# A change to a kernel

A Trainium2 kernel in raw Bass. Each change is traced through the code before it is run; then its result is given, and at the end why.

## The inputs

The reference program's inputs, by name, type and shape:

~~~text
L0_attn_x: float32 [2, 1024, 128]
L0_attn_Wq: float32 [128, 1024]
L0_attn_Wkv: float32 [128, 2048]
L0_attn_Wo: float32 [1024, 128]
L0_attn_bo: float32 [128]
L0_attn_rel_emb: float32 [32, 16]
L0_ffn_gate_w: float32 [8, 128]
L0_ffn_w1: float32 [8, 128, 256]
L0_ffn_w2: float32 [8, 256, 128]
L0_ffn_w3: float32 [8, 128, 256]
L1_attn_ln_gamma: float32 [128]
L1_attn_ln_beta: float32 [128]
L1_attn_light_qkv_w: float32 [128, 1536]
L1_attn_light_out_w: float32 [512, 128]
L1_attn_q_route_tok: float32 [128]
L1_attn_kv_route_tok: float32 [128]
L1_attn_heavy_gamma: float32 [128]
L1_attn_heavy_q_w: float32 [128, 512]
L1_attn_heavy_kv_w: float32 [8, 128, 128]
L1_attn_heavy_null_kv: float32 [2, 8, 64]
L1_attn_heavy_out_w: float32 [512, 128]
L1_attn_null_q_token: float32 [128]
L1_ffn_w_gate: float32 [352, 128]
L1_ffn_w_up: float32 [352, 128]
L1_ffn_w_down: float32 [128, 352]
~~~

## The kernel

This version passes the check below. Parts that the changes do not touch are left out, as marked.

~~~python
import math
from contextlib import ExitStack
import concourse.bass as bass
from concourse import mybir
FP32 = mybir.dt.float32
FP16 = mybir.dt.float16
I32 = mybir.dt.int32
ALU = mybir.AluOpType
ACT = mybir.ActivationFunctionType
AX = mybir.AxisListType
ds = bass.ds
P = 128
BATCH, SEQ, DIM = 2, 1024, 128
TOKENS = BATCH * SEQ
TILES = TOKENS // P
TPB = SEQ // P
BANK = 512
# ... lines 18 to 23 left out
L1_HEADS, L1_PAIRS = 8, 4
WINDOW = 64
MASKED = -1e30
SLOTS = 128
ROPE = DH // 2
# ... lines 29 to 31 left out
    row = vec[ds(head, 1), 0:TABLE_W]
# ... lines 33 to 37 left out
    def sync(self, sp):
        pass
    def gpsimd(self, pool):
        pass
    def tensor(self, pe):
        pass
# ... lines 44 to 47 left out
    def vector(self, dve):
        pass
class Constants(Beside):
    def __init__(self, nc, S, held, x, rel_emb, bucket_onehot):
        self.S, self.x, self.rel_emb, self.bucket_onehot = S, x, rel_emb, bucket_onehot
        sem = nc.alloc_semaphore
# ... lines 54 to 60 left out
    def sync(self, sp):
        for b in range(BATCH):
            sp.dma_start(self.S.X[:, b * TPB:(b + 1) * TPB, :],
                         self.x[b, :, :].rearrange("(i p) d -> p i d", p=P)).then_inc(self.got_x[b], 16)
        sp.dma_start(self.onehot[:, :], self.bucket_onehot).then_inc(self.got_emb, 16)
        sp.dma_start(self.emb[:, :], self.rel_emb).then_inc(self.got_emb, 16)
        sp.wait_ge(self.vec_copied, 4)
        sp.dma_start(self.S.bias_vec, self.bias_row[:, :]).then_inc(self.vec_stored, 16)
        sp.wait_ge(self.vec_stored, 16)
    def gpsimd(self, pool):
        ident = self.S.ident
        pool.memset(ident[:, :], 0.0).then_inc(self.ident_zeroed, 1)
        pool.wait_ge(self.ident_zeroed, 1)
        pool.affine_select(out=ident[:, :], in_=ident[:, :], compare_op=ALU.not_equal, fill=1.0,
                           base=0, pattern=[[-1, P]], channel_multiplier=1).then_inc(self.ident_ready, 1)
    def tensor(self, pe):
        pe.wait_ge(self.got_emb, 32)
        for c in range(4):
            pe.matmul(self.bias_ps[:, c, :], self.emb[:, :], self.onehot[:, c * BANK:(c + 1) * BANK],
                      start=True, stop=True).then_inc(self.vec_ready, 1)
        pe.wait_ge(self.ident_ready, 1)
    def before_group(self, dve, g):
        dve.wait_ge(self.got_x[4 * g // TPB], 16)
    def vector(self, dve):
        for c in range(4):
            dve.wait_ge(self.vec_ready, c + 1)
            dve.tensor_copy(self.bias_row[:, c * BANK:(c + 1) * BANK], self.bias_ps[:, c, :]).then_inc(self.vec_copied, 1)
def chunks(tensor):
    return [tensor[:, g * BANK:(g + 1) * BANK] for g in range(TOKENS // BANK)]
def normalize(nc, S, name, out_T=None, gamma=None, beta=None, src=None, dst=None, beside=None):
    src = S.X if src is None else src
    dst = S.XN if dst is None else dst
    stats_done, aggregated, eps_added, rooted, inverted, normed, turned, copied = S.norm_sems
    calls, turned_calls = S.norm_calls
    S.norm_calls = (calls + 1, turned_calls + (out_T is not None))
# ... lines 96 to 103 left out
        ps = held.enter_context(nc.psum_tensor(f"{name}_ps", [P, 4, BANK], FP32))
        other = beside(held) if beside is not None else Beside()
        block = held.enter_context(nc.Block())
        @block.sync
        def _(sp):
            other.sync(sp)
        @block.gpsimd
        def _(pool):
            other.gpsimd(pool)
# ... lines 113 to 139 left out
        def _(act):
            for g in range(groups):
                tiles = slice(PER * g, PER * g + PER)
                act.wait_ge(eps_added, groups * calls + g + 1)
                act.activation(std[:, tiles], var[:, tiles], ACT.Sqrt).then_inc(rooted, 1)
            other.scalar(act)
            if out_T is not None:
                for g in range(groups):
                    act.wait_ge(turned, TILES * turned_calls + PER * (g + 1))
                    cols = out_T[g]
                    if gamma is None:
                        act.activation(cols, ps[:, g, :], ACT.Copy).then_inc(copied, 1)
                    else:
                        act.activation(cols, ps[:, g, :], ACT.Identity, bias=beta, scale=gamma).then_inc(copied, 1)
        @block.tensor
        def _(pe):
            other.tensor(pe)
            if out_T is not None:
                for i in range(TILES):
                    pe.wait_ge(normed, TILES * calls + i + 1)
                    pe.transpose(ps[:, i // PER, (i % PER) * P:(i % PER + 1) * P], dst[:, i, :],
                                 S.ident[:, :]).then_inc(turned, 1)
# ... lines 162 to 175 left out
    sem = nc.alloc_semaphore
# ... lines 177 to 206 left out
        block = held.enter_context(nc.Block())
# ... lines 208 to 404 left out
        def _(pool):
            pool.wait_ge(bo_in, 16)
            pool.tensor_tensor(S.X[:, :, :], S.X[:, :, :], bo_rows[:, None, :].broadcast_to([P, TILES, DIM]),
                               ALU.add).then_inc(bo_added, 1)
            for m in range(STEPS):
                for h in range(2):
                    pool.wait_ge(sums_inverted, 2 * m + h + 1)
                    pool.tensor_tensor(probs[:, m % RING, h, :], probs[:, m % RING, h, :],
                                       inv[:, m % RING, h:h + 1].broadcast_to([P, SEQ]), ALU.mult).then_inc(probs_scaled, 1)
# ... lines 414 to 471 left out
def experts(nc, S, w1, w2, w3):
# ... lines 473 to 475 left out
    sem = nc.alloc_semaphore
    logits_ready = sem("logits_ready")
    chain, shifted, exped, weights_ready = sem("router_chain"), sem("router_shifted"), sem("router_exp"), sem("router_done")
    w_in = [sem(f"expert_in{i}") for i in range(2)]
    hidden_ready, silu_done, gated = sem("hidden_ready"), sem("silu_done"), sem("hidden_gated")
    y_ready, added = sem("expert_out_ready"), sem("expert_added")
    with ExitStack() as held:
# ... lines 483 to 499 left out
        block = held.enter_context(nc.Block())
        @block.sync
        def _(sp):
            def load(e, parity):
                for n, w in enumerate((w1, w3)):
                    sp.dma_start(w13[:, parity, n, :], w[ds(e, 1), :, :].rearrange("e p n -> p (e n)")).then_inc(w_in[parity], 16)
                sp.dma_start(w2s[:, parity, :, :],
                             w2[ds(e, 1), :, :].rearrange("e (a p) n -> p (e a) n", p=P)).then_inc(w_in[parity], 16)
            load(0, 0)
            load(1, 1)
            with sp.Fori(0, EXPERTS // 2 - 1) as it:
                for parity in range(2):
                    sp.wait_ge(y_ready, CHUNKS * (2 * it + parity + 1))
                    load(2 * it + 2 + parity, parity)
# ... lines 514 to 552 left out
        def _(act):
            act.wait_ge(shifted, 1)
            act.activation(expd[:, :, :], shift[:, :, :], ACT.Exp).then_inc(exped, 1)
            def step(k, half):
                act.wait_ge(hidden_ready, HALVES * k + half + 1)
                if not (isinstance(k, int) and k == 0):
                    act.wait_ge(gated, HALVES * (k - 1) + half + 1)
                act.activation(silu[:, half, :], hidden_ps[:, half, 0, :], ACT.Silu).then_inc(silu_done, 1)
            def steps(k0):
                for j in range(PER_LOOP):
                    for half in range(HALVES):
                        step(k0 + j, half)
            steps(0)
            with act.Fori(1, EXPERTS // 2) as it:
                steps(PER_LOOP * it)
        @block.vector
        def _(dve):
            links = [0]
            def link(ins):
                links[0] += 1
                ins.then_inc(chain, 1)
                dve.wait_ge(chain, links[0])
# ... lines 575 to 599 left out
            def add(k, j, e):
# ... lines 601 to 603 left out
                for t in range(4):
                    i = 4 * (j % CHUNKS) + t
                    ins = dve.scalar_tensor_tensor(S.X[:, i, :], y_ps[:, j % 2, t * P:(t + 1) * P],
                                                   weight[:, i, ds(e, 1)], S.X[:, i, :], ALU.mult, ALU.add)
                ins.then_inc(added, 1)
            def steps(k0, e0, last_loop):
                for j in range(PER_LOOP):
# ... lines 611 to 613 left out
                    add(k0 + j, j, e0 + j // CHUNKS)
            gate(0, 0, 0)
            steps(0, 0, False)
# ... lines 617 to 623 stand in the diff
    PAD = WINDOW
    KW, PADDED = P + 2 * PAD, SEQ + 2 * PAD
# ... lines 626 to 628 left out
    LOOK, AHEAD, RING = 3, 2, 4
    PROJ = 4
    V_PARTS = [range(0, 2), range(2, 4), range(4, 6), range(6, VB)]
    NV = len(V_PARTS)
    sem = nc.alloc_semaphore
# ... lines 634 to 638 left out
    turned_ready, turned_copied = sem("l_turned"), sem("l_turned_copied")
# ... lines 640 to 645 stand in the diff
        qT = held.enter_context(nc.sbuf_tensor("l_qT", [P, 2, SEQ], FP32))
        kT = held.enter_context(nc.sbuf_tensor("l_kT", [P, 2, PADDED], FP32))
        v = held.enter_context(nc.sbuf_tensor("l_v", [P, 2, VB, P], FP32))
        neg = held.enter_context(nc.sbuf_tensor("l_neg", [P, RING, HP, 2, KW], FP32))
        neg_max = held.enter_context(nc.sbuf_tensor("l_neg_max", [P, RING, HP, 2], FP32))
        probs = held.enter_context(nc.sbuf_tensor("l_probs", [P, RING, HP, 2, KW], FP32))
# ... lines 652 to 661 left out
        block = held.enter_context(nc.Block())
# ... lines 663 to 671 left out
        def v_product(u, part):
# ... lines 673 to 678 stand in the diff
            sp.dma_start(R.score4[:, :], S.score_dram).then_inc(R.hops, 16)
            sp.dma_start(R.left[:, 0, :], S.score_dram).then_inc(R.hops, 16)
        @block.gpsimd
        def _(pool):
# ... lines 683 to 687 left out
            pool.affine_select(out=masks[:, :, :], in_=masks[:, :, :], compare_op=ALU.is_ge, fill=MASKED, base=0,
                               pattern=[[0, 3], [1, KW]], channel_multiplier=-1).then_inc(mask_link, 1)
            pool.wait_ge(mask_link, 1)
            pool.affine_select(out=masks[:, :, :], in_=masks[:, :, :], compare_op=ALU.is_ge, fill=MASKED,
                               base=2 * WINDOW, pattern=[[0, 3], [-1, KW]], channel_multiplier=1).then_inc(mask_link, 1)
# ... lines 693 to 699 stand in the diff
                pool.tensor_tensor(probs_n[:, s % RING, :, :, :].rearrange("p h t k -> p (h t) k"),
                                   probs[:, s % RING, :, :, :].rearrange("p h t k -> p (h t) k"),
                                   inv[:, s % RING, :, :].rearrange("p h t -> p (h t)")[:, :, None].broadcast_to([P, HP * 2, KW]),
                                   ALU.mult).then_inc(scaled, 1)
        @block.tensor
        def _(pe):
# ... lines 706 to 833 left out
            def link(ins):
                links[0] += 1
                ins.then_inc(R.chain, 1)
                dve.wait_ge(R.chain, links[0])
# ... lines 838 to 964 left out
        self.S = S
        self.out_ready, self.added = nc.alloc_semaphore("c_out_ready"), nc.alloc_semaphore("c_added")
        self.ps = held.enter_context(nc.psum_tensor("c_ps", [P, 4, BANK], FP32))
    def tensor(self, pe):
        for i in range(TILES):
            b, t = i // TPB, i % TPB
            pe.matmul(self.ps[:, i // 4, (i % 4) * P:(i % 4 + 1) * P], self.S.slotT[:, b, t * P:(t + 1) * P],
                      self.S.heavy[:, b, :], start=True, stop=True).then_inc(self.out_ready, 1)
    def before_group(self, dve, g):
        dve.wait_ge(self.out_ready, 4 * g + 4)
        rows = self.S.X[:, 4 * g:4 * g + 4, :].rearrange("p a b -> p (a b)")
        dve.tensor_tensor(rows, rows, self.ps[:, g, :], ALU.add).then_inc(self.added, 1)
        dve.wait_ge(self.added, g + 1)
class Route:
    ROWS, SUB = 4, 32
    ROUNDS = SLOTS // 8
    LOGK = math.log(SLOTS * 9.0 / 8.0)
    S_OUT, S_IN, SCORE_OUT, SCORE_IN, RANK_OUT, RANK_IN = 16, 48, 64, 96, 112, 144
    def __init__(self, nc, held):
        cur, self.temps = 4.0, []
        for _ in range(20):
# ... lines 986 to 988 left out
        sem = nc.alloc_semaphore
        self.hops, self.chain = sem("route_hops"), sem("route_chain")
# ... lines 991 to 994 left out
        def tensor(name, *shape):
            return held.enter_context(nc.sbuf_tensor(name, list(shape), FP32))
        self.s4, self.s = tensor("s4", self.ROWS, SEQ), tensor("s128", P, self.SUB)
# ... lines 998 to 1002 left out
        self.score4, self.left = tensor("score4", self.ROWS, SEQ), tensor("left4", self.ROWS, 2, SEQ)
# ... lines 1004 to 1009 stand in the diff
        self.S, self.a, self.gb = S, a, gb
        sem = nc.alloc_semaphore
# ... lines 1012 to 1019 left out
        R, S, a = self.S.route, self.S, self.a
# ... lines 1021 to 1034 left out
    def gpsimd(self, pool):
        R = self.S.route
# ... lines 1037 to 1041 left out
        pool.affine_select(out=R.own4[:, :], in_=R.own4[:, :], compare_op=ALU.is_ge, fill=0.0, base=0,
                           pattern=[[1, P]], channel_multiplier=-R.SUB).then_inc(self.own_link, 1)
        pool.wait_ge(self.own_link, 2)
        pool.affine_select(out=R.own4[:, :], in_=R.own4[:, :], compare_op=ALU.is_ge, fill=0.0, base=R.SUB - 1,
                           pattern=[[-1, P]], channel_multiplier=R.SUB).then_inc(R.own_ready, 1)
    def tensor(self, pe):
        R, S = self.S.route, self.S
        pe.wait_ge(self.tok_in, 32)
        for c in range(4):
            if c == 3:
                pe.wait_ge(self.s_copied, 1)
            pe.matmul(self.s_ps[:, c % 3, :], self.toks[:, :], S.XT[:, c * BANK:(c + 1) * BANK],
                      start=True, stop=True).then_inc(self.s_ready, 1)
        pe.wait_ge(R.own_ready, 1)
        pe.matmul(self.blocks_ps[:, 0:P], R.own4[:, :], R.own4[:, :], start=True, stop=True).then_inc(self.blocks_ready, 1)
    def vector(self, dve):
        R = self.S.route
        for c in range(4):
            dve.wait_ge(self.s_ready, c + 1)
            dve.tensor_copy(self.s_rows[:, c * BANK:(c + 1) * BANK], self.s_ps[:, c % 3, :]).then_inc(self.s_copied, 1)
        dve.wait_ge(self.blocks_ready, 1)
# ... lines 1063 to 1178 stand in the diff
    qk_turned, qk_copied = sem("h_qk_turned"), sem("h_qk_copied")
    s_ready, s_shifted, s_exp, p_ready = sem("h_scores"), sem("h_shifted"), sem("h_exp"), sem("h_probs")
# ... lines 1181 to 1186 stand in the diff
        wo = held.enter_context(nc.sbuf_tensor("h_wo", [P, L1_PAIRS, DIM], FP32))
        gamma = held.enter_context(nc.sbuf_tensor("h_gamma", [P, 1], FP32))
        null_k = held.enter_context(nc.sbuf_tensor("h_null_k", [P, L1_PAIRS], FP32))
        null_v = held.enter_context(nc.sbuf_tensor("h_null_v", [L1_HEADS, DH], FP32))
        null_v_diag = held.enter_context(nc.sbuf_tensor("h_null_v_diag", [L1_HEADS, L1_HEADS, DH], FP32))
        got = held.enter_context(nc.sbuf_tensor("h_got", [P, ROWS, GATHER_W], FP32))
        sq = held.enter_context(nc.sbuf_tensor("h_sq", [P, ROWS, DIM], FP32))
        ssq = held.enter_context(nc.sbuf_tensor("h_ssq", [P, ROWS], FP32))
        norm = held.enter_context(nc.sbuf_tensor("h_norm", [P, ROWS], FP32))
# ... lines 1196 to 1201 left out
        qk = held.enter_context(nc.sbuf_tensor("h_qk", [P, 2, BATCH, L1_HEADS, 2, ROPE], FP32))
        v = held.enter_context(nc.sbuf_tensor("h_v", [P, BATCH, L1_HEADS, DH], FP32))
        qT = held.enter_context(nc.sbuf_tensor("h_qT", [P, BATCH, L1_PAIRS, P], FP32))
        kT = held.enter_context(nc.sbuf_tensor("h_kT", [P, BATCH, L1_PAIRS, KEYS], FP32))
        top = held.enter_context(nc.sbuf_tensor("h_top", [P, L1_HEADS], FP32))
        sc = held.enter_context(nc.sbuf_tensor("h_s", [P, L1_HEADS, KEYS], FP32))
        ex = held.enter_context(nc.sbuf_tensor("h_e", [P, L1_HEADS, KEYS], FP32))
# ... lines 1209 to 1225 stand in the diff
                for side in range(2):
                    sp.dma_start(wo[side * DH:(side + 1) * DH, 2 * odd:2 * odd + 2, :],
                                 w_out[side, odd, :, :, :]).then_inc(w_in, 16)
            sp.dma_start(gamma[:, :], a["L1_attn_heavy_gamma"].rearrange("(p o) -> p o", o=1)).then_inc(w_in, 16)
            for odd in range(2):
                sp.dma_start(null_v[4 * odd:4 * odd + 4, :],
                             a["L1_attn_heavy_null_kv"][1, odd::2, :]).then_inc(w_in, 16)
            for h in range(2):
# ... lines 1234 to 1261 stand in the diff
                if b:
                    pe.wait_ge(q_roped, b)
                    pe.wait_ge(k_roped, b)
                    pe.wait_ge(v_done, b)
                pe.matmul(ps[:, 0, :], xsT[:, b, :], qw[:, :], start=True, stop=True).then_inc(q_ready, 1)
                for half in range(2):
# ... lines 1268 to 1273 stand in the diff
                if b:
                    pe.wait_ge(qk_copied, 2 * b)
# ... lines 1276 to 1280 left out
            def scores(b):
# ... lines 1282 to 1285 left out
                for n, h in enumerate(ORDER):
                    rows = slice((h % 2) * DH, (h % 2 + 1) * DH)
                    at = (n % PER_BANK) * KEYS
                    last = pe.matmul(ps[:, n // PER_BANK, at:at + KEYS], qT[rows, b, h // 2, :],
                                     kT[rows, b, h // 2, :], start=True, stop=True)
                last.then_inc(s_ready, 1)
            def turn_probs(b):
# ... lines 1293 to 1298 stand in the diff
            def output(b):
                pe.wait_ge(s_shifted, BATCH)
# ... lines 1301 to 1325 left out
            project_output(0)
            turn_output(1)
# ... lines 1328 to 1339 stand in the diff
            for b in range(BATCH):
                act.wait_ge(qk_turned, b + 1)
                act.activation(qT[:, b, :, :].rearrange("p a b -> p (a b)"), ps[:, 3, :], ACT.Copy).then_inc(qk_copied, 1)
# ... lines 1343 to 1362 left out
            def copy_turned_output(b):
# ... lines 1364 to 1366 left out
                act.activation(oT[:, :, :].rearrange("p a b -> p (a b)"), ps[:, OUT_T_BANK[b], :], ACT.Copy).then_inc(o_turned_copied, 1)
# ... lines 1368 to 1376 left out
        def _(dve):
            links = [0]
            def link(ins):
# ... lines 1380 to 1399 stand in the diff
                row = 2 * n + b
                cos = got[:, row, DIM:DIM + ROPE][:, None, None, :]
                sin = got[:, row, DIM + ROPE:DIM + 2 * ROPE][:, None, :]
                for heads, t in halves:
# ... lines 1404 to 1406 left out
                    for side in range(2):
                        ins = dve.tensor_tensor(rb[:, lo:hi, side, :], t[:, :, 1 - side, :],
# ... lines 1409 to 1412 left out
                ins.then_inc(done, 1)
                dve.wait_ge(done, b + 1)
            for b in range(BATCH):
# ... lines 1416 to 1421 left out
                gain = got[:, 2 + b, DIM + 2 * ROPE + 1:DIM + 2 * ROPE + 2]
                for m in range(2):
                    ins = dve.tensor_scalar(v[:, b, 4 * m:4 * m + 4, :],
# ... lines 1425 to 1430 stand in the diff
                    dve.wait_ge(s_exp, b)
                t = ps[:, 0:SB, 0:PER_BANK * KEYS].rearrange("p n (h k) -> p n h k", k=KEYS)
                link(dve.tensor_reduce(top[:, :].rearrange("p (n h) -> p n h", n=SB), t, AX.X, ALU.max))
                for n in range(SB):
                    lo, hi = n * PER_BANK, (n + 1) * PER_BANK
                    ins = dve.tensor_tensor(sc[:, lo:hi, :], t[:, n, :, :], top[:, lo:hi, None].broadcast_to([P, PER_BANK, KEYS]),
                                            ALU.subtract)
                ins.then_inc(s_shifted, 1)
                dve.wait_ge(s_exp, b + 1)
                link(dve.tensor_reduce(total[:, :], ex[:, :, :], AX.X, ALU.add))
                link(dve.reciprocal(inv[:, :], total[:, :]))
                if b:
# ... lines 1443 to 1452 stand in the diff
    link(dve.tensor_reduce(top, src, AX.X, ALU.max, apply_absolute_value=True))
    first_wait()
    link(dve.tensor_scalar(scale, top, 1.0 / 6.0, 1e-12, ALU.mult, ALU.max))
# ... lines 1456 to 1461 left out
class Fp4Weights:
    WB = 4
    LINKS = 7
    def __init__(self, nc, held, w_gate, w_up, w_down):
        self.raw = (w_gate, w_up, w_down)
        self.inner = w_gate.shape[0]
        self.rows = self.inner // self.WB
        sem = nc.alloc_semaphore
        self.loaded, self.chain, self.rounded, self.unshifted, self.done = (
# ... lines 1471 to 1481 stand in the diff
    def jobs(self):
        for j, (raw, out) in enumerate(((self.gate_up_raw[:, :, :, :].rearrange("p a b c -> p (a b c)"),
                          self.gate_up[:, :, :, :].rearrange("p a b c -> p (a b c)")),
                         (self.down_raw[:, :], self.down[:, :]))):
            rows, cols = raw.shape
# ... lines 1487 to 1490 left out
    def sync(self, sp):
        for n, w in enumerate(self.raw[:2]):
            sp.dma_start(self.gate_up_raw[:, n, :, :], w.rearrange("(m p) d -> p m d", p=self.rows)).then_inc(self.loaded, 16)
        sp.dma_start(self.down_raw[:, :], self.raw[2]).then_inc(self.loaded, 16)
    def vector(self, dve):
        links = [0]
        def link(ins):
            links[0] += 1
            ins.then_inc(self.chain, 1)
            dve.wait_ge(self.chain, links[0])
        dve.wait_ge(self.loaded, 48)
        for raw, out, rows, cols, work in self.jobs():
            fp4_scale_and_round(dve, link, lambda: None, work, raw.rearrange("p (b n) -> p b n", n=16)).then_inc(self.rounded, 1)
    def gpsimd(self, pool):
        for j, (raw, out, rows, cols, work) in enumerate(self.jobs()):
# ... lines 1506 to 1523 left out
    sem = nc.alloc_semaphore
    chain, rounded_ready, unshifted, rounded_done = sem("f_chain"), sem("f_rounded"), sem("f_unshifted"), sem("f_job_done")
    w_turned, w_copied, x_turned, x_copied = sem("f_w_turned"), sem("f_w_copied"), sem("f_x_turned"), sem("f_x_copied")
    picked, up_ready, silu_done, gated = sem("f_x_picked"), sem("f_up"), sem("f_silu"), sem("f_gated")
# ... lines 1528 to 1532 left out
        wide = held.enter_context(nc.sbuf_tensor("f_wide", [P, 2, COLS], FP32))
# ... lines 1534 to 1544 left out
        h_ps = held.enter_context(nc.psum_tensor("f_h_ps", [P, GT, BANK], FP32))
        y_ps = held.enter_context(nc.psum_tensor("f_y_ps", [P, 2, BANK], FP32))
        block = held.enter_context(nc.Block())
# ... lines 1548 to 1556 left out
        def _(sp):
            for part in range(4):
                n = TILES // 4
                sp.wait_ge(added, n // GT * (part + 1))
                b, lo = part // 2, part % 2 * n * P
                sp.dma_start(out[b, lo:lo + n * P, :].rearrange("(i p) d -> p i d", p=P),
                             S.X[:, part * n:(part + 1) * n, :]).then_inc(stored, 16)
            sp.wait_ge(stored, 64)
# ... lines 1565 to 1699 left out
                def link(ins):
                    step[0] += 1
                    ins.then_inc(chain, 1)
                    dve.wait_ge(chain, LINKS * j + step[0])
# ... lines 1704 to 1727 left out
GATHER_W = DIM + 2 * ROPE + 2
# ... lines 1729 to 1738 left out
        S.fp4_weights = Fp4Weights(nc, kept, a["L1_ffn_w_gate"], a["L1_ffn_w_up"], a["L1_ffn_w_down"])
        layer1_attention(nc, S, a)
        fp4_ffn(nc, S, out)
def layer1_attention(nc, S, a):
    with (nc.sbuf_tensor("OTL", [P, L1_PAIRS, TOKENS], FP32) as S.OTL,
          nc.sbuf_tensor("gathered_from", [P, TILES, GATHER_W], FP32) as S.src,
          nc.sbuf_tensor("slotT", [P, BATCH, SEQ], FP32) as S.slotT,
          nc.sbuf_tensor("heavy", [P, BATCH, DIM], FP32) as S.heavy,
          ExitStack() as held):
        S.XN = S.src[:, :, 0:DIM]
        normalize(nc, S, "ln2", chunks(S.XT))
        S.route = Route(nc, held)
        with (nc.sbuf_tensor("XLT", [P, BATCH, SEQ + 2 * WINDOW], FP32) as S.XLT,
              nc.sbuf_tensor("light_qkv", [P, 3 * L1_HEADS * DH], FP32) as S.light_qkv):
            with (nc.sbuf_tensor("XL", [P, TILES, DIM], FP32) as XL,
                  nc.sbuf_tensor("ln_gb", [P, 2], FP32) as gb):
# ... lines 1755 to 1763 stand in the diff
def program(nc, a, out):
    S = Shared()
    S.X = nc.alloc_sbuf_tensor("X", [P, TILES, DIM], FP32)
    S.XT = nc.alloc_sbuf_tensor("XT", [P, TOKENS], FP32)
    S.ident = nc.alloc_sbuf_tensor("ident", [P, P], FP32)
    S.gateT = nc.alloc_sbuf_tensor("gateT", [P, EXPERTS], FP32)
    S.wo_in, S.gate_in = nc.alloc_semaphore("wo_in"), nc.alloc_semaphore("gate_in")
    S.s_dram = nc.dram_tensor("s_dram", [2, TOKENS], FP32, kind="Internal").ap()
    S.score_dram = nc.dram_tensor("score_dram", [4, SEQ], FP32, kind="Internal").ap()
    S.rank_dram = nc.dram_tensor("rank_dram", [4, SEQ], FP32, kind="Internal").ap()
    S.bias_vec = nc.dram_tensor("bias_vec", [L0_HEADS, 2 * SEQ], FP32, kind="Internal").ap()
    S.norm_sems = [nc.alloc_semaphore(f"norm_{n}") for n in
                   ("stats", "aggregated", "eps_added", "rooted", "inverted", "normed", "turned", "copied")]
    S.norm_calls = (0, 0)
# ... lines 1778 to 1801 left out
~~~

## The check

Each version is built for the chip and then run in the instruction-level simulator with its race detector on. The run must end, and the outputs must be finite and agree with the reference within bounds. A version can fail by a data race, a semaphore race, a deadlock, NaN or inf, wrong values, a read of memory that it has not written, or a refusal by the build. The simulator fills memory that was never written with NaN and refuses most reads of bytes that still belong to an earlier tile.

## Change 1, to the kernel above

~~~diff
--- before.py
+++ after.py
@@ -617,7 +617,7 @@
             with dve.Fori(1, EXPERTS // 2 - 1) as it:
                 steps(PER_LOOP * it, 2 * it, False)
             steps(STEPS - PER_LOOP, EXPERTS - 2, True)
-def window_attention(nc, S):
+def window_attention(nc, S, a):
     R = S.route
     EARLY = 4
     HP, TP = 2, 4
@@ -640,6 +640,7 @@
     pv_done, stored = sem("l_pv_done"), sem("l_out_stored")
     DESCENT = {s: EARLY + s for s in range(len(R.temps) - 1 - EARLY)}
     FIRST_CHOICE = len(DESCENT) + 1
+    NULL_PARTS = {4 * n + 2: n for n in range(4)}
     CHOICE = {FIRST_CHOICE + n: n for n in range(R.ROUNDS) if FIRST_CHOICE + n < STEPS}
     with ExitStack() as held:
         masks = held.enter_context(nc.sbuf_tensor("l_masks", [P, 3, KW], FP32))
@@ -673,6 +674,10 @@
             return FIRST_V[part] if u == 0 else v_ps
         @block.sync
         def _(sp):
+            sp.dma_start(R.null_row[:, :], a["L1_attn_null_q_token"].partition_broadcast(P)).then_inc(R.extras_in, 16)
+            for b in range(BATCH):
+                sp.dma_start(S.src[:, b * TPB:(b + 1) * TPB, DIM:DIM + 2 * ROPE],
+                             a["rope_table"].rearrange("(i p) n -> p i n", p=P)).then_inc(R.extras_in, 16)
             sp.wait_ge(R.scored, 1)
             sp.dma_start(S.score_dram.rearrange("r (j c) -> (r j) c", c=R.SUB), R.e[:, :]).then_inc(R.hops, 16)
             sp.wait_ge(R.hops, R.SCORE_OUT)
@@ -693,7 +698,24 @@
             pool.wait_ge(mask_link, 2)
             pool.memset(masks[:, 1, 0:PAD], MASKED).then_inc(masks_ready, 1)
             pool.memset(masks[:, 2, KW - PAD:KW], MASKED).then_inc(masks_ready, 1)
+            pool.memset(R.ones4[:, :], 1.0).then_inc(R.made_on_pool, 1)
+            pool.iota(R.number[:, :], pattern=[[1, SLOTS]], base=1, channel_multiplier=0,
+                      allow_small_or_imprecise_dtypes=True).then_inc(R.made_on_pool, 1)
+            pool.iota(R.slot_of_p[:, :], pattern=[[1, 1]], base=1, channel_multiplier=1,
+                      allow_small_or_imprecise_dtypes=True).then_inc(R.made_on_pool, 1)
+            pool.wait_ge(R.extras_in, 48)
             for s in range(STEPS):
+                if s in NULL_PARTS:
+                    rows = S.X[:, 4 * NULL_PARTS[s]:4 * NULL_PARTS[s] + 4, :]
+                    pool.tensor_tensor(rows, rows, R.null_row[:, None, :].broadcast_to([P, 4, DIM]),
+                                       ALU.add).then_inc(R.null_added, 1)
+                if s == FIRST_CHOICE + 2:
+                    pool.wait_ge(R.hops, R.SCORE_IN)
+                    pool.wait_ge(R.made_on_pool, 3)
+                    pool.tensor_tensor(R.gain4[:, :], R.ones4[:, :], R.score4[:, :], ALU.subtract).then_inc(R.made_on_pool, 1)
+                if s == FIRST_CHOICE + 3:
+                    pool.wait_ge(R.made_on_pool, 4)
+                    pool.tensor_tensor(R.gain4[:, :], R.gain4[:, :], R.score4[:, :], ALU.add).then_inc(R.made_on_pool, 1)
                 pool.wait_ge(inverted, s + 1)
                 if s >= RING:
                     pool.wait_ge(turned_ready, s - RING + 1)
@@ -1004,6 +1026,10 @@
         self.best8 = tensor("best8", self.ROWS, 8)
         self.light_wo, self.wo_in = tensor("light_wo", P, L1_PAIRS, DIM), sem("light_wo_in")
         self.qkv_in = sem("light_qkv_in")
+        self.ones4, self.gain4 = tensor("ones4", self.ROWS, SEQ), tensor("gain4", self.ROWS, SEQ)
+        self.number, self.slot_of_p = tensor("slot_number", P, SLOTS), tensor("slot_of_p", P, 1)
+        self.null_row, self.extras_in, self.null_added = tensor("null_row", P, DIM), sem("extras_in"), sem("null_added")
+        self.made_on_pool = sem("made_on_pool")
         self.edges_zeroed = sem("light_edges_zeroed")
 class RouteScores(Beside):
     def __init__(self, nc, S, a, gb, held):
@@ -1063,116 +1089,18 @@
         dve.tensor_copy(R.same_row[:, :], self.blocks_ps[:, 0:P]).then_inc(self.blocks_copied, 1)
     def scalar(self, act):
         act.wait_ge(self.gb_in, 32)
-def route_slots(nc, S, a):
+def routed_attention(nc, S, a):
     R = S.route
-    ROWS = R.ROWS
-    sem = nc.alloc_semaphore
-    hops, chain, iota_ready, ranked = R.hops, sem("slots_chain"), sem("iota_ready"), sem("ranked")
-    columns_ready, places_in, unchosen_ready = sem("columns_ready"), sem("places_in"), sem("unchosen_ready")
-    null_in, null_ready, light_ready, light_added = sem("null_in"), sem("null_rows_ready"), sem("light_out_ready"), sem("light_added")
-    last_left = R.left[:, R.ROUNDS % 2, :]
-    with ExitStack() as held:
-        chosen = held.enter_context(nc.sbuf_tensor("chosen4", [ROWS, SEQ], FP32))
-        ones4 = held.enter_context(nc.sbuf_tensor("ones4", [ROWS, SEQ], FP32))
-        place = held.enter_context(nc.sbuf_tensor("place4", [ROWS, SEQ], FP32))
-        slot4 = held.enter_context(nc.sbuf_tensor("slot4", [ROWS, SEQ], FP32))
-        gain = held.enter_context(nc.sbuf_tensor("gain4", [ROWS, 2, SEQ], FP32))
-        col = held.enter_context(nc.sbuf_tensor("slot_col", [P, TPB, 2, ROWS], FP32))
-        slot_rows = held.enter_context(nc.sbuf_tensor("slot_rows", [P, BATCH, SEQ], FP32))
-        number = held.enter_context(nc.sbuf_tensor("slot_number", [P, SLOTS], FP32))
-        slot_of_p = held.enter_context(nc.sbuf_tensor("slot_of_p", [P, 1], FP32))
-        unchosen = held.enter_context(nc.sbuf_tensor("unchosen", [ROWS, SEQ], FP32))
-        null_row = held.enter_context(nc.sbuf_tensor("null_row", [ROWS, DIM], FP32))
-        null_rows = held.enter_context(nc.sbuf_tensor("null_rows", [ROWS, BATCH, DIM], FP32))
-        light_ps = held.enter_context(nc.psum_tensor("light_ps", [P, TILES // 4, BANK], FP32))
-        col_ps = held.enter_context(nc.psum_tensor("col_ps", [P, TPB, 2, ROWS], FP32))
-        block = held.enter_context(nc.Block())
-        @block.sync
-        def _(sp):
-            sp.dma_start(null_row[:, :], a["L1_attn_null_q_token"].partition_broadcast(ROWS)).then_inc(null_in, 16)
-            for b in range(BATCH):
-                sp.dma_start(S.src[:, b * TPB:(b + 1) * TPB, DIM:DIM + 2 * ROPE],
-                             a["rope_table"].rearrange("(i p) n -> p i n", p=P)).then_inc(places_in, 16)
-            sp.wait_ge(ranked, 1)
-            sp.dma_start(S.rank_dram, slot4[:, :]).then_inc(hops, 16)
-            sp.wait_ge(hops, R.RANK_OUT)
-            for b in range(BATCH):
-                sp.dma_start(slot_rows[:, b, :], S.rank_dram[b, :].partition_broadcast(P)).then_inc(hops, 16)
-            sp.wait_ge(places_in, 32)
-        @block.gpsimd
-        def _(pool):
-            pool.memset(ones4[:, :], 1.0).then_inc(iota_ready, 1)
-            pool.iota(number[:, :], pattern=[[1, SLOTS]], base=1, channel_multiplier=0,
-                      allow_small_or_imprecise_dtypes=True).then_inc(iota_ready, 1)
-            pool.iota(slot_of_p[:, :], pattern=[[1, 1]], base=1, channel_multiplier=1,
-                      allow_small_or_imprecise_dtypes=True).then_inc(iota_ready, 1)
-            pool.wait_ge(null_in, 16)
-            pool.affine_select(out=null_rows[:, :, :], in_=null_row[:, None, :].broadcast_to([ROWS, BATCH, DIM]),
-                               compare_op=ALU.is_equal, fill=0.0, base=0, pattern=[[-1, BATCH], [0, DIM]],
-                               channel_multiplier=1).then_inc(null_ready, 1)
-        @block.tensor
-        def _(pe):
-            def project_light(g):
-                for i in range(4 * g, 4 * g + 4):
-                    b, t = i // TPB, i % TPB
-                    dst = light_ps[:, g, (i % 4) * P:(i % 4 + 1) * P]
-                    for pair in range(L1_PAIRS):
-                        pe.matmul(dst, S.OTL[:, pair, i * P:(i + 1) * P], R.light_wo[:, pair, :], start=pair == 0,
-                                  stop=False)
-                    if i == 0:
-                        pe.wait_ge(null_ready, 1)
-                        pe.wait_ge(unchosen_ready, 1)
-                    last = pe.matmul(dst, unchosen[:, t * P:(t + 1) * P], null_rows[:, b, :], start=False, stop=True)
-                last.then_inc(light_ready, 1)
-            pe.wait_ge(R.wo_in, 16)
-            project_light(0)
-            pe.wait_ge(ranked, 2)
-            for t in range(TPB):
-                pe.transpose(col_ps[:, t, 0, :], slot4[:, t * P:(t + 1) * P], S.ident[0:ROWS, 0:ROWS])
-                last = pe.transpose(col_ps[:, t, 1, :], gain[:, 1, t * P:(t + 1) * P], S.ident[0:ROWS, 0:ROWS])
-            last.then_inc(columns_ready, 1)
-            for g in range(1, TILES // 4):
-                project_light(g)
-        @block.vector
-        def _(dve):
-            links = [0]
-            def link(ins):
-                links[0] += 1
-                ins.then_inc(chain, 1)
-                dve.wait_ge(chain, links[0])
-            dve.wait_ge(iota_ready, 3)
-            dve.tensor_scalar(unchosen[:, :], last_left, 0.0, None, ALU.is_ge).then_inc(unchosen_ready, 1)
-            dve.tensor_scalar(gain[:, 0, :], R.score4[:, :], -1.0, 1.0, ALU.mult, ALU.add)
-            link(dve.tensor_scalar(chosen[:, :], last_left, 0.0, None, ALU.is_lt))
-            link(dve.tensor_tensor_scan(place[:, :], ones4[:, :], chosen[:, :], 0.0, ALU.mult, ALU.add))
-            dve.tensor_tensor(slot4[:, :], place[:, :], chosen[:, :], ALU.mult).then_inc(ranked, 1)
-            dve.tensor_tensor(gain[:, 1, :], R.score4[:, :], gain[:, 0, :], ALU.add).then_inc(ranked, 1)
-            dve.wait_ge(columns_ready, 1)
-            link(dve.tensor_copy(col[:, :, :, :], col_ps[:, :, :, :]))
-            for row in range(ROWS):
-                dve.tensor_tensor(S.picks[:, row, :, :], number[:, None, :].broadcast_to([P, TPB, SLOTS]),
-                                  col[:, :, 0, row:row + 1].broadcast_to([P, TPB, SLOTS]), ALU.is_equal)
-            for b in range(BATCH):
-                dve.tensor_copy(S.src[:, b * TPB:(b + 1) * TPB, DIM + 2 * ROPE:],
-                                col[:, :, 1, b:b + BATCH + 1:BATCH])
-            def add_light(g):
-                dve.wait_ge(light_ready, g + 1)
-                rows = S.X[:, 4 * g:4 * g + 4, :].rearrange("p a b -> p (a b)")
-                dve.tensor_tensor(rows, rows, light_ps[:, g, :], ALU.add).then_inc(light_added, 1)
-            for g in range(2):
-                add_light(g)
-            dve.wait_ge(hops, R.RANK_IN)
-            for b in range(BATCH):
-                dve.tensor_scalar(S.slotT[:, b, :], slot_rows[:, b, :], slot_of_p[:, :], None, ALU.is_equal)
-            for g in range(2, TILES // 4):
-                add_light(g)
-def routed_attention(nc, S, a):
+    last_left, spare_left = R.left[:, R.ROUNDS % 2, :], R.left[:, (R.ROUNDS + 1) % 2, :]
     ROWS, KEYS = 4, SLOTS + 1
     ORDER = list(range(0, L1_HEADS, 2)) + list(range(1, L1_HEADS, 2))
     SB, PER_BANK = 4, L1_HEADS // 4
     OUT_BANK, OUT_T_BANK, Y_BANK = (0, 3), (1, 4), (2, 7)
     sem = nc.alloc_semaphore
-    w_in, picked, picked_copied = sem("h_in"), sem("h_picked"), sem("h_picked_copied")
+    w_in, kvw_in, picked = sem("h_in"), sem("h_kvw_in"), sem("h_picked")
+    hops, ranked, columns_turned = R.hops, sem("ranked"), sem("columns_turned")
+    gains_placed, picks_made = sem("gains_placed"), sem("picks_made")
+    light_ready, light_added = sem("light_out_ready"), sem("light_added")
     kvw_turned, kvw_copied, chain, nv_ready = sem("kvw_turned"), sem("kvw_copied"), sem("h_chain"), sem("null_v_ready")
     squared, rooted, normed, xs_turned, xs_copied = sem("h_squared"), sem("h_rooted"), sem("h_normed"), sem("h_xs_turned"), sem("h_xs_copied")
     q_ready, q_roped, k_ready, k_roped, v_ready, v_done = sem("h_q"), sem("h_q_roped"), sem("h_k"), sem("h_k_roped"), sem("h_v"), sem("h_v_done")
@@ -1181,6 +1109,8 @@
     p_turned, p_copied, o_ready, o_copied = sem("h_probs_turned"), sem("h_probs_copied"), sem("h_out"), sem("h_out_copied")
     o_turned, o_turned_copied, y_ready, y_done = sem("h_out_turned"), sem("h_out_turned_copied"), sem("h_y"), sem("h_y_done")
     with ExitStack() as held:
+        slot4 = held.enter_context(nc.sbuf_tensor("slot4", [ROWS, SEQ], FP32))
+        col = held.enter_context(nc.sbuf_tensor("slot_col", [P, TPB, ROWS], FP32))
         qw = held.enter_context(nc.sbuf_tensor("h_qw", [P, L1_HEADS * DH], FP32))
         kvw = held.enter_context(nc.sbuf_tensor("h_kvw", [P, L1_HEADS, DIM], FP32))
         kvwT = held.enter_context(nc.sbuf_tensor("h_kvwT", [P, L1_HEADS, P], FP32))
@@ -1209,17 +1139,18 @@
         total = held.enter_context(nc.sbuf_tensor("h_sum", [P, L1_HEADS], FP32))
         inv = held.enter_context(nc.sbuf_tensor("h_inv", [P, L1_HEADS], FP32))
         pr = held.enter_context(nc.sbuf_tensor("h_p", [P, L1_HEADS, KEYS], FP32))
-        pT = held.enter_context(nc.sbuf_tensor("h_pT", [P, L1_HEADS, P], FP32))
+        pT = kvw
         p_nullT = held.enter_context(nc.sbuf_tensor("h_p_nullT", [L1_HEADS, P], FP32))
         o = held.enter_context(nc.sbuf_tensor("h_o", [P, L1_HEADS * DH], FP32))
         oT = held.enter_context(nc.sbuf_tensor("h_oT", [P, L1_PAIRS, P], FP32))
-        S.fp4_weights.work_space(nc, held)
+        S.fp4_weights.work_space(nc, held, S.XT[:, :].rearrange("p (n c) -> p n c", n=2))
         ps = held.enter_context(nc.psum_tensor("h_ps", [P, 8, BANK], FP32))
+        slot_cols, gain_cols = [ps[:, bank, 0:TPB * ROWS].rearrange("p (t r) -> p t r", r=ROWS) for bank in (6, 5)]
+        LIGHT_BANK = 7
         block = held.enter_context(nc.Block())
         @block.sync
         def _(sp):
-            S.fp4_weights.sync(sp)
-            sp.dma_start(kvw[:, :, :], a["L1_attn_heavy_kv_w"].rearrange("h d i -> d h i")).then_inc(w_in, 16)
+            sp.dma_start(kvw[:, :, :], a["L1_attn_heavy_kv_w"].rearrange("h d i -> d h i")).then_inc(kvw_in, 16)
             sp.dma_start(qw[:, :], a["L1_attn_heavy_q_w"]).then_inc(w_in, 16)
             w_out = a["L1_attn_heavy_out_w"].rearrange("(a s o p) n -> s o p a n", a=2, s=2, o=2)
             for odd in range(2):
@@ -1234,28 +1165,62 @@
                 sp.dma_start(null_k[h * DH:(h + 1) * DH, :],
                              a["L1_attn_heavy_null_kv"][0, h::2, :].rearrange("a d -> d a"),
                              allow_slow_non_contiguous=True).then_inc(w_in, 16)
+            S.fp4_weights.sync(sp)
+            sp.wait_ge(ranked, 1)
+            sp.dma_start(S.rank_dram, slot4[:, :]).then_inc(hops, 16)
+            sp.wait_ge(hops, R.RANK_OUT)
+            for b in range(BATCH):
+                sp.dma_start(S.slotT[:, b, :], S.rank_dram[b, :].partition_broadcast(P)).then_inc(hops, 16)
         @block.gpsimd
         def _(pool):
-            pool.wait_ge(w_in, 176)
+            pool.wait_ge(w_in, 160)
             pool.affine_select(out=null_v_diag[:, :, :], in_=null_v[:, None, :].broadcast_to([L1_HEADS, L1_HEADS, DH]),
                                compare_op=ALU.is_equal, fill=0.0, base=0, pattern=[[-1, L1_HEADS], [0, DH]],
                                channel_multiplier=1).then_inc(nv_ready, 1)
             S.fp4_weights.gpsimd(pool)
         @block.tensor
         def _(pe):
+            def light(piece):
+                g = piece // 2
+                if piece == 0:
+                    pe.wait_ge(R.wo_in, 16)
+                if piece % 2 == 0 and g > 0:
+                    pe.wait_ge(light_added, g)
+                for i in range(2 * piece, 2 * piece + 2):
+                    for pair in range(L1_PAIRS):
+                        last = pe.matmul(ps[:, LIGHT_BANK, (i % 4) * P:(i % 4 + 1) * P], S.OTL[:, pair, i * P:(i + 1) * P],
+                                         R.light_wo[:, pair, :], start=pair == 0, stop=pair == L1_PAIRS - 1)
+                if piece % 2 == 1:
+                    last.then_inc(light_ready, 1)
+            def turn_columns(rows, cols):
+                for t in range(TPB):
+                    last = pe.transpose(cols[:, t, :], rows[:, t * P:(t + 1) * P], S.ident[0:ROWS, 0:ROWS])
+                last.then_inc(columns_turned, 1)
+            pe.wait_ge(R.made_on_pool, 5)
+            turn_columns(R.gain4, gain_cols)
+            light(0)
+            pe.wait_ge(ranked, 1)
+            turn_columns(slot4, slot_cols)
+            light(1)
+            pe.wait_ge(R.extras_in, 48)
+            pe.wait_ge(gains_placed, 1)
             for row in range(ROWS):
+                pe.wait_ge(picks_made, row + 1)
                 for t in range(TPB):
                     last = pe.matmul(ps[:, row, 0:GATHER_W], S.picks[:, row, t, :],
                                      S.src[:, (row % 2) * TPB + t, :], start=t == 0, stop=t == TPB - 1)
                 last.then_inc(picked, 1)
-            pe.wait_ge(w_in, 176)
+            pe.wait_ge(kvw_in, 16)
             for h in range(L1_HEADS):
                 last = pe.transpose(ps[:, 4 + h // 4, (h % 4) * P:(h % 4 + 1) * P], kvw[:, h, :], S.ident[:, :])
             last.then_inc(kvw_turned, 1)
+            light(2)
+            light(3)
             pe.wait_ge(normed, ROWS)
             for row in range(ROWS):
                 last = pe.transpose(ps[:, 6, row * P:(row + 1) * P], xs[:, row, :], S.ident[:, :])
             last.then_inc(xs_turned, 1)
+            pe.wait_ge(w_in, 160)
             pe.wait_ge(xs_copied, 1)
             pe.wait_ge(kvw_copied, 2)
             for b in range(BATCH):
@@ -1268,6 +1233,8 @@
                     last = pe.matmul(ps[:, 1 + half, :], xsT[:, 2 + b, :],
                                      kvwT[:, 4 * half:4 * half + 4, :].rearrange("p a b -> p (a b)"), start=True, stop=True)
                 last.then_inc(k_ready, 1)
+                light(4 + 2 * b)
+                light(5 + 2 * b)
             for b in range(BATCH):
                 pe.wait_ge(q_roped, b + 1)
                 pe.wait_ge(k_roped, b + 1)
@@ -1293,6 +1260,8 @@
                 pe.wait_ge(p_ready, b + 1)
                 if b:
                     pe.wait_ge(p_copied, 3 * b)
+                else:
+                    pe.wait_ge(light_added, 4)
                 for h in range(L1_HEADS):
                     pe.transpose(ps[:, 5 + h // 4, (h % 4) * P:(h % 4 + 1) * P], pr[:, h, 0:SLOTS], S.ident[:, :])
                 pe.transpose(ps[0:L1_HEADS, 7, 0:P], pr[:, :, SLOTS], S.ident[:, :]).then_inc(p_turned, 1)
@@ -1328,12 +1297,16 @@
             project_output(1)
         @block.scalar
         def _(act):
+            for row in range(ROWS):
+                act.wait_ge(picked, row + 1)
+                act.activation(sq[:, row, :], ps[:, row, 0:DIM], ACT.Square,
+                               accum_out=ssq[:, row:row + 1]).then_inc(squared, 1)
+            act.wait_ge(squared, ROWS)
+            act.activation(norm[:, :], ssq[:, :], ACT.Sqrt).then_inc(rooted, 1)
             act.wait_ge(kvw_turned, 1)
             for half in range(2):
                 act.activation(kvwT[:, 4 * half:4 * half + 4, :].rearrange("p a b -> p (a b)"), ps[:, 4 + half, :],
                                ACT.Copy).then_inc(kvw_copied, 1)
-            act.wait_ge(squared, 1)
-            act.activation(norm[:, :], ssq[:, :], ACT.Sqrt).then_inc(rooted, 1)
             act.wait_ge(xs_turned, 1)
             act.activation(xsT[:, :, :].rearrange("p a b -> p (a b)"), ps[:, 6, :], ACT.Copy,
                            scale=gamma[:, 0:1]).then_inc(xs_copied, 1)
@@ -1380,20 +1353,39 @@
                 links[0] += 1
                 ins.then_inc(chain, 1)
                 dve.wait_ge(chain, links[0])
-            S.fp4_weights.vector(dve)
+            def add_light(g):
+                dve.wait_ge(light_ready, g + 1)
+                if g == 0:
+                    dve.wait_ge(R.null_added, 4)
+                rows = S.X[:, 4 * g:4 * g + 4, :].rearrange("p a b -> p (a b)")
+                dve.tensor_tensor(rows, rows, ps[:, LIGHT_BANK, :], ALU.add).then_inc(light_added, 1)
+            dve.wait_ge(R.made_on_pool, 3)
+            chosen, place = R.s4, spare_left
+            link(dve.tensor_scalar(chosen[:, :], last_left, 0.0, None, ALU.is_lt))
+            link(dve.tensor_tensor_scan(place, R.ones4[:, :], chosen[:, :], 0.0, ALU.mult, ALU.add))
+            dve.tensor_tensor(slot4[:, :], place, chosen[:, :], ALU.mult).then_inc(ranked, 1)
+            dve.wait_ge(columns_turned, 1)
+            for b in range(BATCH):
+                ins = dve.tensor_copy(S.src[:, b * TPB:(b + 1) * TPB, DIM + 2 * ROPE:], gain_cols[:, :, b:b + BATCH + 1:BATCH])
+            ins.then_inc(gains_placed, 1)
+            dve.wait_ge(columns_turned, 2)
+            link(dve.tensor_copy(col[:, :, :], slot_cols))
+            for row in range(ROWS):
+                dve.tensor_tensor(S.picks[:, row, :, :], R.number[:, None, :].broadcast_to([P, TPB, SLOTS]),
+                                  col[:, :, row:row + 1].broadcast_to([P, TPB, SLOTS]), ALU.is_equal).then_inc(picks_made, 1)
+            add_light(0)
             for row in range(ROWS):
                 dve.wait_ge(picked, row + 1)
                 ins = dve.tensor_copy(got[:, row, :], ps[:, row, 0:GATHER_W])
             link(ins)
-            link(dve.tensor_tensor(sq[:, :, :], got[:, :, 0:DIM], got[:, :, 0:DIM], ALU.mult))
-            dve.tensor_reduce(ssq[:, :], sq[:, :, :], AX.X, ALU.add).then_inc(squared, 1)
             dve.wait_ge(rooted, 1)
             link(dve.tensor_scalar(norm1[:, :], norm[:, :], 1e-12, None, ALU.max))
             link(dve.reciprocal(rnorm[:, :], norm1[:, :]))
             for row in range(ROWS):
                 dve.tensor_scalar(xs[:, row, :], got[:, row, 0:DIM], rnorm[:, row:row + 1], DIM ** 0.5,
                                   ALU.mult, ALU.mult).then_inc(normed, 1)
-            dve.wait_ge(w_in, 176)
+            add_light(1)
+            dve.wait_ge(w_in, 160)
             for b in range(BATCH):
                 dve.tensor_copy(kT[:, b, :, SLOTS:KEYS], null_k[:, :, None])
             def rope(n, b, halves, done):
@@ -1425,6 +1417,7 @@
                                             ps[:, 1 + m, :].rearrange("p (h s r) -> p h s r", s=2, r=DH)[:, :, 1, :],
                                             gain, None, ALU.mult)
                 ins.then_inc(v_done, 1)
+                add_light(2 + b)
             for b in range(BATCH):
                 dve.wait_ge(s_ready, b + 1)
                 if b:
@@ -1443,10 +1436,14 @@
                     dve.wait_ge(p_turned, b)
                 dve.tensor_tensor(pr[:, :, :], ex[:, :, :], inv[:, :, None].broadcast_to([P, L1_HEADS, KEYS]),
                                   ALU.mult).then_inc(p_ready, 1)
+            dve.wait_ge(hops, R.RANK_IN)
+            for b in range(BATCH):
+                dve.tensor_scalar(S.slotT[:, b, :], S.slotT[:, b, :], R.slot_of_p[:, :], None, ALU.is_equal)
+            S.fp4_weights.vector(dve)
             for b in range(BATCH):
                 dve.wait_ge(y_ready, b + 1)
-                dve.tensor_scalar(S.heavy[:, b, :], ps[:, Y_BANK[b], 0:DIM], got[:, b, DIM + 2 * ROPE:DIM + 2 * ROPE + 1], None,
-                                  ALU.mult).then_inc(y_done, 1)
+                dve.scalar_tensor_tensor(S.heavy[:, b, :], ps[:, Y_BANK[b], 0:DIM], got[:, b, DIM + 2 * ROPE:DIM + 2 * ROPE + 1],
+                                         R.null_row[:, :], ALU.mult, ALU.subtract).then_inc(y_done, 1)
 def fp4_scale_and_round(dve, link, first_wait, work, src):
     top, inv, y, expo, scale, magic, rounded = work
     shape = [src.shape[0], src.shape[1], 16]
@@ -1471,11 +1468,11 @@
             sem("fw_in"), sem("fw_chain"), sem("fw_rounded"), sem("fw_unshifted"), sem("fw_done"))
         self.gate_up = held.enter_context(nc.sbuf_tensor("f_wq", [self.rows, 2, self.WB, DIM], FP32))
         self.down = held.enter_context(nc.sbuf_tensor("f_wdq", [P, self.inner], FP32))
-    def work_space(self, nc, held):
+    def work_space(self, nc, held, wide):
         self.gate_up_raw = held.enter_context(nc.sbuf_tensor("f_wraw", [self.rows, 2, self.WB, DIM], FP32))
         self.down_raw = held.enter_context(nc.sbuf_tensor("f_wdraw", [P, self.inner], FP32))
         widths = (2 * self.WB * DIM, self.inner)
-        self.wide = held.enter_context(nc.sbuf_tensor("fw_wide", [P, 2, widths[0]], FP32))
+        self.wide = wide
         self.small = held.enter_context(nc.sbuf_tensor("fw_small", [P, 2, widths[0] // 16], FP32))
         self.handed = [held.enter_context(nc.sbuf_tensor(f"fw_handed{j}", [P, 2, widths[j]], FP32)) for j in range(2)]
         self.scale = [held.enter_context(nc.sbuf_tensor(f"fw_scale{j}", [P, widths[j] // 16], FP32)) for j in range(2)]
@@ -1755,9 +1752,8 @@
                 padded_chunks = [S.XLT[:, g // 2, WINDOW + g % 2 * BANK:WINDOW + (g % 2 + 1) * BANK] for g in range(4)]
                 normalize(nc, S, "ln_light", padded_chunks, gamma=gb[:, 0:1], beta=gb[:, 1:2], src=S.XN, dst=XL,
                           beside=lambda stack: RouteScores(nc, S, a, gb, stack))
-            window_attention(nc, S)
+            window_attention(nc, S, a)
         with nc.sbuf_tensor("picks", [P, 4, TPB, SLOTS], FP32) as S.picks:
-            route_slots(nc, S, a)
             routed_attention(nc, S, a)
         S.XN = S.XT[:, :].rearrange("p (i d) -> p i d", d=DIM)
         normalize(nc, S, "ln3", beside=lambda stack: Combine(nc, S, stack))
~~~

### Trace

1. The diff, hunk by hunk.
- `window_attention` takes `a`. `NULL_PARTS` = {2:0, 6:1, 10:2, 14:3}.
- Its sync queue gains three loads, to `R.null_row` and two slices of `S.src`, on `extras_in`.
- Its Pool queue gains a memset, two iotas, four adds into `S.X` (`null_added`) and two ops on `gain4` (`made_on_pool`).
- `Route` gains ones4, gain4, number, slot_of_p, null_row and three semaphores.
- `route_slots` goes; its work moves into `window_attention` and `routed_attention`. `pT` becomes `kvw`, and `wide` becomes a view of `S.XT`.
- PSUM: gain columns in bank 5, slot columns in bank 6, light output in bank 7.
- Sync: `kvw` has its own semaphore, so `w_in` ends at 160. The rank hops go directly into `slotT`.
- PE: `light(piece)`, column turns, per-row `picks_made`.
- ACT: Square with `accum_out` straight from PSUM.
- DVE: `add_light`, ranking, picks, in-place `slotT`, later fp4 work, and `heavy` minus the null row.

2. Counts. The old 176 was 11 DMAs: kvw 1, qw 1, wo 4, gamma 1, null_v 2, null_k 2. Without kvw it is 10, which is 160. `kvw_in` is 16 and PE waits for 16. `extras_in` is 3 x 16 = 48, and Pool waits for 48 before its loop. A wait for the full total cannot be met by partial completions.

3. `made_on_pool`: memset 1, iotas 2 and 3, gain4 4 and 5. The first gain4 op waits for 3, the second for 4, so the Pool-to-Pool read is fenced. Do both ops happen? They sit at `FIRST_CHOICE + 2` and `+ 3`. STEPS is 32 and `FIRST_CHOICE` is 17, so the two ops sit at steps 19 and 20, inside the loop. Both are reached, and the PE wait for 5 is met.

4. Could `pool.wait_ge(R.hops, R.SCORE_IN)` close a cycle? The hops need `R.scored`, which ACT raises at the end of the descent. Pool reaches FIRST_CHOICE + 2 only after `inverted` has reached that step number, so DVE is already past the descent. The DVE lines are left out, but the step numbering supports this order.

5. Null token. Old: unchosen tokens of rows 0 and 1 received it. New: every X row receives it, and `heavy = y * gain - null_row` goes through `slotT` to the chosen ones. Each chosen token has one slot of 128, so the value is removed there exactly once. The four parts cover tiles 0-15. `add_light(0)` waits for `null_added` 4 before touching X. The sums agree to rounding.

6. Ranking on DVE. `chosen = R.s4`, `place = left[:, 1]` and `last_left = left[:, 0]`, as ROUNDS is 16. They are distinct buffers, all starting at partition 0. Both predecessors are linked before `slot4` is written. `ranked` has one increment, and both waits ask for 1.

7. Rank hop. `hops` stands at 96 and the store makes 112 = RANK_OUT. Two loads make 144 = RANK_IN, which DVE awaits before the in-place `is_equal`. Source and destination are the same pattern, so even the two-port mode reads each element before its own write. No other writer of `slotT` is printed.

8. Banks 5 and 6. PE turns gain4 into bank 5 and increments `columns_turned` to 1. DVE makes two copies; the second raises `gains_placed`. Is bank 5 overwritten early by the kvw transposes? PE waits for `gains_placed` 1 first. Bank 6 is next written by the xs transposes, after `normed` 4, which DVE raises after its col copy. Slice `b:b+3:2` gives rows b and b+2, as before.

9. Bank 7. `light(0)` and `light(1)` fill columns 0-511 and raise `light_ready` to 1. DVE's `add_light(0)` raises `light_added` to 1, for which `light(2)` waits. Middle trip: `light(4)` waits for 2, given by `add_light(1)` after xs; that needed `light_ready` 2 from `light(3)`, issued before PE's wait on `normed`. Last: `light(6)` waits for 3 from `add_light(2)`, after v of b=0, which needs `light_ready` 3 from `light(5)` in trip b=0. `add_light(3)` gives 4. `turn_probs(0)` waits for 4 before using bank 7. No cycle. `start` clears the bank's bits only between finished groups, so no partial sum is lost.

10. Picks. DVE raises `picks_made` 1 to 4 after `gains_placed`, and PE row r waits for r+1. DVE then does `add_light(0)`, whose matmuls precede the picks on PE. All six source parts are in place: XN from ln2, rope by `extras_in` 48, gains by `gains_placed`.

11. Squares. Both ACT's `ps[:, row, 0:DIM]` and DVE's `ps[:, row, 0:GATHER_W]` are released by `picked >= row + 1`. Nothing orders these two reads of one bank. The Trainium skill's PSUM page says reads by two engines in one bank and quadrant collide on silicon. DVE may be late for row 0, since it first does the remaining picks and `add_light(0)`, but for row 3 both can start together. Is it a fault of this check? The data race it names needs accesses to the same memory unordered; two reads leave the bytes unchanged, and whether the detector flags read against read is not shown. This stays open as the main risk.

12. ACT's `accum_out` fills all four ssq columns. ACT waits for `squared` 4 before Sqrt, the fence needed for an accumulator output. Banks 0-3 are rewritten only after `xs_copied` and `normed`, which follow both readers.

13. `pT = kvw`, [P, 8, 128] in both uses. PE's kvw transposes complete before its p transposes, and ACT writes pT after `p_turned`. No overlap. `wide`: XT is 2048 columns, split to [P, 2, 1024], and widths[0] = 2*4*128 = 1024. No printed line of this block reads XT, and ln3 rewrites it later. The `jobs` slices are left out.

14. `heavy`: one PSUM tensor, one SBUF row and a [P,1] scalar; legal. DVE's fp4 work now precedes it, and Pool depends only on `w_in`, `nv_ready`'s source and fp4 hand-offs, so no cycle forms. Pool ops touch SBUF only.

15. Space. The Route additions are about 9 KiB per partition during window attention. That total cannot be formed, because lines 652-661 are left out. In the routed block, wide (8 KiB) and pT (4 KiB) go.

16. Weighing. Counts, bank reuse, the null-token algebra and queue orders close. The riskiest new access is the ACT Square beside the DVE copy of the same bank: against later writers it is closed by `pe.wait_ge(xs_copied, 1)`, and between themselves they only read. The forecast is a pass, with a bank conflict (B) as the chief alternative and space (H) behind it.

Verdict before the run: it passes the check (chance of passing: 66 in 100).

### Result

The version failed with a data race.

~~~text
PsumBankConflict: PSUM bank conflict (core 0): Activation READ(h_ps) and the earlier DVE READ(h_ps) both use PSUM bank 0, partitions 0-31, and nothing orders them: the earlier instruction is DVE instruction #1886 and engine Activation is only synchronized with DVE instructions through #1881.
Prior Instruction I-12814 : DVE TensorCopy wait:S[h_picked]>=1 out=[dt.float32@h_got_set:[[776, 128], [1, 194]]] in=[dt.float32@h_ps_set:[[4096, 128], [1, 194]]] 
Current Instruction I-12748 : ACT Activation wait:S[h_picked]>=1 out=[dt.float32@h_sq_set:[[512, 128], [1, 128]], dt.float32@h_ssq_set:[[4, 128], [1, 1]]] in=[dt.float32@h_ps_set:[[4096, 128], [1, 128]], 0, 1, 0] func=ActivationFunctionType.Square  update:S[h_squared]++1
~~~

## Trying a fix

Step 11 found this: DVE #1886, the `got` copy, and the ACT Square both wait only for `h_picked` 1 and read bank 0; Activation is synchronized with DVE only through #1881. One repair is to order the two reads for every row; ACT's existing `squared` count can do that.

~~~diff
--- before.py
+++ after.py
@@ -1376,5 +1376,5 @@
             add_light(0)
             for row in range(ROWS):
-                dve.wait_ge(picked, row + 1)
+                dve.wait_ge(squared, row + 1)
                 ins = dve.tensor_copy(got[:, row, :], ps[:, row, 0:GATHER_W])
             link(ins)
~~~

Each DVE copy now follows the Square of its own bank, and through ACT's `picked` wait also the matmuls. Those four Squares wait for no later DVE work, because all `picks_made` increments precede the copies, so no cycle forms. `squared` still ends at 4 and no storage is added. Left are the dependence on ordering passed through ACT, and a fault in left-out lines that this one hid. Chance of passing: 82 in 100.

The patched version failed with a data race.

~~~text
RaceCondition: Single-core race (core 0)
READ(h_gamma) without proper synchronization with prior op WRITE(h_gamma) that updates h_in to 96, but this READ only waited on h_in >= 0. The prior op is SDMA packets on HWDGE queue of SP (qSPDynamicHW) engines 0,1,2,3,4,5,6,7,8,9,10,11,12,13,14,15 (#1089 on engine 0).
Prior Instruction I-12460 :  SP DMACopy out=[dt.float32@h_gamma_set:[[1, 128], [1, 1]]] in=[dt.float32@in_L1_attn_heavy_gamma_set:[[1, 128], [1, 1]]] queue=qSPDynamicHW mode=Copy oob_is_err=True cce_op=AluOpType.bypass single_packet=False ant_dge_precooked=True  update:S[h_in]+=16
Current Instruction I-12761 : ACT Activation wait:S[h_xs_turned]>=1 out=[dt.float32@h_xsT_set:[[512, 128], [1, 512]]] in=[dt.float32@h_ps_set+3072:[[4096, 128], [1, 512]], 0, dt.float32@h_gamma_set:[[1, 128], [1, 1]], 0] func=ActivationFunctionType.Copy  update:S[h_xs_copied]++1
~~~

### A second try, on top of the first

The first fault is gone, and one that it hid now shows. `h_in` is `w_in`: `qw` takes it to 16, the four `wo` loads to 80 and `gamma` to 96, the message's count. ACT's `xsT` activation reads `gamma` as its scale but waits only for `xs_turned`. Before the change PE waited for `w_in` 176 ahead of the `kvw` transposes, which covered ACT through `kvw_turned`. The change put `kvw_in` there and moved PE's wait, now 160, behind the xs transposes, so `xs_turned` says nothing of `gamma`. A wait of ACT's own on `w_in` has to ask for the full 160, since partial completions of several DMAs can make up 96. A wait at the reader leaves PE's transposes free. The other printed readers, of `qw`, `null_k` and `null_v`, wait for 160.

~~~diff
--- before.py
+++ after.py
@@ -1308,4 +1308,5 @@
                 act.activation(kvwT[:, 4 * half:4 * half + 4, :].rearrange("p a b -> p (a b)"), ps[:, 4 + half, :],
                                ACT.Copy).then_inc(kvw_copied, 1)
+            act.wait_ge(w_in, 160)
             act.wait_ge(xs_turned, 1)
             act.activation(xsT[:, :, :].rearrange("p a b -> p (a b)"), ps[:, 6, :], ACT.Copy,
~~~

The ten loads that make 160 are issued before the sync queue's first wait, so ACT's new wait is met and closes no cycle. It covers `gamma` ahead of its only printed reader; nothing is added to memory or to any count. What remains is a third fault hidden by this one, in later bank use or the `S.XT` work space, where lines are left out; the traced orders there favour a pass. Chance of passing: 80 in 100.

The patched version passed the check.

The run bears out both waits: the bank conflict and the `gamma` race are gone, though the patched version was not run on a chip. Both are cures and keep all moved work. What they give up is overlap: each DVE copy of a row follows ACT's Square of it, and the xs copy follows all ten `w_in` loads, which PE's next matmuls need anyway. The printed lines show no further place to mend.

## Why change 1 failed

Two engines in one PSUM bank and quadrant must be ordered, reads against reads included. The Trainium skill's PSUM page measured a ScalarE read beside a VectorE read raising `PSUM_COLLISION`, with mostly wrong data, so on a chip the values read could be wrong when the two overlap. Before the change the squares were a DVE `tensor_tensor` on `got`, so only DVE read these banks at this stage. The second fault's rule: each engine that reads a loaded operand needs a wait, its own or passed on, that covers the load.

The trace in hindsight. Step 11 found the exact pair and the page's warning, then set them aside: "two reads leave the bytes unchanged". It judged the pair by bytes and left open whether the detector flags read against read. The check's text names a data race and does not mention bank conflicts, but the PSUM page includes reads against reads, and the result counts the bank conflict as a data race. Step 16 repeats the error with "between themselves they only read".

Step 2 counted 160 but did not ask who still relies on that wait before reading `gamma`. Step 16's "queue orders close" was therefore false for the `gamma` read as well.

Step 10 says "six source parts" but names three: XN, rope and gains. The count is six only if each is counted once per batch.

To carry over. When a change moves work to another engine that reads a PSUM bank, look for an order, by a direct semaphore or one passed on through another engine, between it and every other engine using that bank and quadrant, reads included. When a wait is split or moved later, recheck each operand it used to cover on other engines.
